# A change to a kernel

A Trainium2 kernel in raw Bass. Each change is traced through the code before it is run; then its result is given, and at the end why.

## The inputs

From the reference program:

~~~python
kernel_name = 'mk_adj_preln_d1_adj_r2_5f6166'
_drawn_inputs = setup_inputs
def setup_inputs(seed: int=0):
    np.random.seed(seed)
    _w = jnp.asarray
    def _rec_inputs():
        import jax
        import jax.numpy as jnp
        _gk = jax.random.key(seed)
        x = 7.22e-05 + 1 * jax.random.normal(jax.random.fold_in(_gk, 1), (64, 128, 1024), jnp.float32)
        _a = jax.random.bernoulli(jax.random.fold_in(_gk, 2), 0.03125, (128, 128))
        _a = jnp.logical_or(_a, jnp.swapaxes(_a, -1, -2))
        _a = jnp.logical_or(_a, jnp.eye(128, dtype=bool))
        _af = _a.astype(jnp.float32)
        _af = _af * jax.random.uniform(jax.random.fold_in(_gk, 3), (128, 128), jnp.float32, 0.05, 0.27663)
        adj = _af
        return (x, adj)
    x, adj = _rec_inputs()
    def _L0_gnn_setup():
        import jax, jax.numpy as jnp
        import numpy as np
        N, B, T = (1024, 16, 128)
        key = jax.random.key(seed)
        k1, k2, k3, k4 = jax.random.split(key, 4)
        x = jax.random.normal(k1, (B, T, N), dtype=jnp.float32)
        weight = jax.random.normal(k2, (T, T), dtype=jnp.float32) * (1.0 / np.sqrt(T))
        bias = jax.random.normal(k3, (T,), dtype=jnp.float32) * 0.01
        u = jax.random.uniform(k4, (N * N, 2), dtype=jnp.float32, minval=1e-06, maxval=1.0 - 1e-06)
        gumbel = -jnp.log(-jnp.log(u))
        return {'x': x, 'weight': weight, 'bias': bias, 'gumbel': gumbel}
    _L0_gnn_all = _L0_gnn_setup()
    _L0_gnn_in = {k: v for k, v in _L0_gnn_all.items() if k in ('bias', 'gumbel')}
    del _L0_gnn_all
    return {'x': x, 'adj': adj, 'L0_gnn_bias': _L0_gnn_in['bias'], 'L0_gnn_gumbel': _L0_gnn_in['gumbel']}
def setup_inputs(seed=0):
    import zlib
    import numpy as np
    out = dict(_drawn_inputs(seed))
    spreads = {}
    factors = {'L0_gnn_bias': 6.683, 'L0_gnn_gumbel': 5.902}
    for name, (base, spread) in spreads.items():
        noise = np.random.default_rng([zlib.crc32(name.encode()), seed]).standard_normal(out[name].shape)
        drawn = base * np.exp(spread * noise) if base else spread * noise
        out[name] = jnp.asarray(drawn.astype(out[name].dtype))
    for name, factor in factors.items():
        out[name] = (out[name] * factor).astype(out[name].dtype)
    return out
~~~

## The kernel

This version passes the check below. Parts that the changes do not touch are left out, as marked.

~~~python
from contextlib import ExitStack
import concourse.bass as bass
from concourse import mybir
ALU = mybir.AluOpType
ACT = mybir.ActivationFunctionType
AX_X = mybir.AxisListType.X
F32 = mybir.dt.float32
F16 = mybir.dt.float16
P = 128
BODY1 = 16
KEPT = (0, 8)
KEEP_AFTER = (4, 11)
NORM_GROUPS = tuple((j, 2) for j in range(0, BODY1, 2))
LAST_GROUPS = NORM_GROUPS[:-1] + ((BODY1 - 2, 1), (BODY1 - 1, 1))
POOLED = (1, 3, 6)
BODY = 8
RESIDENT = 0
GUMBEL_SLOTS = 7
POOL_MARGINS = 6
EPS = 1e-5
NORM_MIN = 1e-12
TINY = 1e-30
COMMON_SCALE = 0.125
W_SCALE = 1024.0
Y_SCALE = 256.0
A_SCALE = 2.0 ** 14
Q_MIN = 1e-6
def gnn_kernel(nc, x, adj, bias, gumbel, out):
    B, T, N = x.shape
    C = N // P
    H = 512
    TRIPS1, TRIPS = B // BODY1, B // BODY
    NG, HS = len(NORM_GROUPS), 8
    PAIRS = BODY // 2
    HC = C // 2
    NK, QC = len(KEPT), 2
# ... lines 37 to 39 left out
    with ExitStack() as ctx:
        def sb(name, shape, dt=F32):
            return ctx.enter_context(nc.sbuf_tensor(name, shape, dt))
        def sem(name):
            return ctx.enter_context(nc.semaphore(name))
        xring = sb("xring", [P, BODY, N])
        hring = sb("hring", [P, 5, N])
        ybuf = sb("ybuf", [P, 7, N])
        zbuf = sb("zbuf", [P, 4, N])
        obuf = sb("obuf", [P, 4, N])
# ... lines 50 to 58 left out
        w_unit = sb("w_unit", [P, P])
# ... lines 60 to 94 left out
        sq = zbuf[:, 2, :]
        x1 = ([xring[:, k, :] for k in range(8)] + [ybuf[:, k, :] for k in range(7)] + [obuf[:, 0, :]])
        gum7 = a16[:, :, :, :, :].bitcast(F32).rearrange("p k m c n -> p (k m c n)").rearrange(
            "p (r n) -> p r n", r=GUMBEL_SLOTS)
        gum = [gum7[:, k, :] for k in range(GUMBEL_SLOTS)] + [
            obuf[:, 2:4, :].rearrange("p a n -> p (a n)")]
        g0, g1 = ([g.rearrange("p (d g) -> p g d", g=2)[:, k, :] for g in gum] for k in (0, 1))
        margin = g0
        h1 = [hring[:, k, :] for k in range(4)] + [zbuf[:, k, :] for k in (1, 2, 3)] + [obuf[:, 1, :]]
        def tile16(half, mat, k):
            return a16[:, half, mat, 2 * k:2 * k + 2, :].rearrange("p c n -> p (c n)")
        sim_flat = xring[:, 4:8, :].rearrange("p a n -> p (a n)")
        sim_start = [sum(C - 1 - m for m in range(k)) * P for k in range(C)]
        def sim_copy(k, c):
            a = sim_start[k] + (c - k - 1) * P
            return sim_flat[:, a:a + P]
        masked = [tile16(half, mat, k) for half, mat in ((0, 5), (1, 5), (1, 3), (1, 4)) for k in (0, 1)]
        count16 = [tile16(c // 4, 1 + c // 2 % 2, c % 2) for c in range(C)]
        squares = a16[:, 0, 0, :, :].bitcast(F32).rearrange("p c n -> p (c n)")
        first_h = {4: hring[:, 0, :], 5: hring[:, 1, :]}
        rows_hi, rows_lo = xring[:, 4:8, :], xring[:, 0:4, :]
        spare = hring[:, 3:5, :].rearrange("p a (b n) -> p (a b) n", b=2)
        side = hring[:, 3, 0:H]
        x_first = {j: obuf[:, j % 4, :] for j in range(2, BODY)}
        z = zbuf[:, :, :].rearrange("p a (b n) -> p (a b) n", b=2)
        y16 = ybuf[:, :, :].bitcast(F16).rearrange("p a n -> p (a n)").rearrange(
            "p (q k u n) -> p q k u n", q=2, k=2, u=7)
        h32 = hring[:, 2, :]
        h16 = [hring[:, k, :].bitcast(F16).rearrange("p (k n) -> p k n", k=2) for k in (0, 1)]
        o = [[obuf[:, 2 * q + b, :] for b in (0, 1)] for q in (0, 1)]
        LO, HI = slice(0, H), slice(H, N)
        ps = ctx.enter_context(nc.psum_tensor("ps", [P, 8, H], F32))
        pair = [ps[:, 2 * k:2 * k + 2, :].rearrange("p a n -> p (a n)") for k in range(4)]
        ps_avg = pair[0]
        ps_xw1 = pair[1]
        ps_w = ps[:, 7, :]
        ps_back = [ps[:, g % 2, g // 2 * QC * P:(g // 2 + 1) * QC * P] for g in range(C // QC)]
        ps_sim = [pair[k] for k in (2, 0, 1, 3)] * 2
        ps_sym = [pair[k] for k in (2, 0, 1, 3)]
        ps_com = [pair[2], pair[0]]
        ps_diag = pair[1]
        ps_top = [ps[:, 6, :], ps[:, 0, :]]
        ps_q = pair[2]
        ps_a, ps_b, ps_d = ([ps[:, 3 * q + k, :] for q in (0, 1)] for k in range(3))
        ps_xw2 = pair[3]
        FIRST_OUT = ((0, LO, ps_a[0]), (1, LO, ps_b[0]), (0, HI, ps_d[0]), (1, HI, ps_a[1]))
        s_consts = sem("consts_loaded")
        s_bias = sem("bias_loaded")
        s_x1 = [sem(f"x1_loaded{j}") for j in range(BODY1)]
        s_gum = [sem(f"gumbel_loaded{k}") for k in range(C)]
        s_x2 = [sem(f"x2_loaded{j}") for j in range(BODY)]
        s_store = [sem(f"stored{k}") for k in range(4)]
        s_ident = sem("ident_built")
# ... lines 148 to 192 left out
        s_cnt = sem("top_count_read")
        s_k0 = sem("k0_ready")
        s_kap = sem("kappa_chain")
        s_wout = sem("w_out_ready")
        s_e = sem("root_ready")
        s_a32 = sem("a32_ready")
        s_t = sem("t_ready")
        s_ahi = sem("a_high_ready")
        s_alo = sem("a_low_ready")
        s_xf = {j: sem(f"x_first_loaded{j}") for j in range(2, BODY)}
        s_first = sem("first_pair_block_read")
        s_fh = sem("first_h_ready")
        s_spill = sem("xw_of_batch_4_stored")
        s_h32 = sem("h32_ready")
        s_hhi = sem("h_high_ready")
        s_hlo = sem("h_low_ready")
        s_xw2 = sem("xw2_ready")
        s_z = sem("z_ready")
        s_zs = sem("z_sums_ready")
        s_yhi = sem("y_high_ready")
        s_y = sem("y_ready")
        s_mm = sem("product_ready")
        s_v = sem("partial_sum_read")
        s_c = sem("block_read")
        s_out = sem("out_ready")
        s_xbias = sem("last_x_with_bias")
        s_end = sem("last_half_ready")
        block = ctx.enter_context(nc.Block())
        def before(i, j):
            return sum(k not in EARLY for k in range(1, j)) if isinstance(i, int) and i == 0 else (
                (BODY - 1) * i + j - 1 - len(EARLY))
        ALL_NORMS = NG * TRIPS1 + len(LAST_GROUPS)
        parts = [p5[:, 24 * k:24 * k + 24].rearrange("p (b k) -> p b k", b=2) for k in range(len(POOLED))]
# ... lines 226 to 232 left out
        def pooled(i, g):
            return g == POOLED[0] or g in POOLED and not (isinstance(i, int) and i == TRIPS1 - 1)
        def plain(i, q):
            if isinstance(i, int) and i == TRIPS1 - 1:
                return plain3[{0: 0, 2: 1, 3: 0, 4: 2, 5: 1, 6: 0}[q]]
            rank = [k for k in range(NG) if k not in POOLED].index(q)
            return plain3[2 if rank == NG - len(POOLED) - 1 else rank % 2]
        def moments_before(g, i):
            return sum(n for k, (_, n) in enumerate(groups_of(i)[:g]) if not pooled(i, k))
        def chain_before(g, i):
            return sum(13 if pooled(i, k) else 3 for k in range(g))
        MOMENTS, CHAIN = BODY1 - 2 * len(POOLED), 3 * NG + 10 * len(POOLED)
        def groups_of(i):
            return LAST_GROUPS if isinstance(i, int) and i == TRIPS1 - 1 else NORM_GROUPS
        def norm_group(j, i=0):
            return [a + n > j for a, n in groups_of(i)].index(True)
        GROUPS = ((0, 2), (2, 1), (3, 2), (5, 2))
        A12 = 6
        EARLY = (1, 4, 5)
        FIRST, SECOND = (0, A12, 1, 2), (3, 4, 5, 6)
        @block.sync
        def _(sp):
            for q in s_store:
                sp.sem_inc(q, 16)
            sp.dma_start(w[:], adj).then_inc(s_consts, 16)
            sp.dma_start(x1[0], x[0]).then_inc(s_x1[0], 16)
            sp.dma_start(x1[1], x[1]).then_inc(s_x1[1], 16)
            sp.dma_start(bias_sb[:], bias_col).then_inc(s_bias, 16)
            for j in range(2, BODY1):
                sp.dma_start(x1[j], x[j]).then_inc(s_x1[j], 16)
            def load1(i, j):
                sp.wait_ge(s_h, BODY1 * (i - 1) + j + 1)
                sp.dma_start(x1[j], x[BODY1 * i + j]).then_inc(s_x1[j], 16)
            def load_gumbel(c):
                sp.dma_start(gum[c], gumbel_rows[c]).then_inc(s_gum[c], 16)
            with sp.Fori(1, TRIPS1 - 1) as i:
                for j in range(BODY1):
                    load1(i, j)
            for j in range(BODY1):
                load1(TRIPS1 - 1, j)
            for c in range(C):
                load_gumbel(c)
            sp.wait_ge(s_adj, C)
            for j in range(2, BODY):
                if j > 5:
                    sp.wait_ge(s_hhi, j - 5)
                sp.dma_start(x_first[j], x[j]).then_inc(s_xf[j], 16)
            sp.wait_ge(s_t, 4)
            for j in (0, 1, 2, 3):
                sp.dma_start(xring[:, j, :], x[j]).then_inc(s_x2[j], 16)
            sp.wait_ge(s_alo, 11)
            for j in (4, 5, 6, 7):
                sp.dma_start(xring[:, j, :], x[j]).then_inc(s_x2[j], 16)
            def store_and_reload(i, j, more):
                sp.wait_ge(s_out, BODY * i + j + 1)
                sp.dma_start(out[BODY * i + j], o[j // 2 % 2][j % 2]).then_inc(s_store[j % 4], 16)
                if more:
                    sp.dma_start(xring[:, j, :], x[BODY * (i + 1) + j]).then_inc(s_x2[j], 16)
            with sp.Fori(0, TRIPS - 1) as i:
                for j in range(BODY):
                    store_and_reload(i, j, True)
            for j in range(BODY - 2):
                store_and_reload(TRIPS - 1, j, False)
            sp.wait_ge(s_end, 1)
            sp.dma_start(out[B - 1][:, HI], o[1][1][:, HI]).then_inc(s_store[3], 16)
            store_and_reload(TRIPS - 1, BODY - 2, False)
            sp.wait_ge(s_end, 2)
            sp.dma_start(out[B - 1][:, LO], o[1][1][:, LO]).then_inc(s_store[3], 16)
            for k, q in enumerate(s_store):
                sp.wait_ge(q, 16 * (B // 4 + (2 if k == 3 else 1)))
        @block.gpsimd
        def _(pool):
# ... lines 305 to 389 left out
            def z_sums(r):
                pool.wait_ge(s_z, 2 * r + 2)
                pool.wait_ge(s_y, 4 * r + 4)
                nc.gpsimd.tensor_tensor(z[:, 4, :], z[:, 0, :], z[:, 3, :], ALU.add).then_inc(s_zs, 1)
                pool.wait_ge(s_zs, 4 * r + 1)
                nc.gpsimd.tensor_tensor(z[:, 5, :], z[:, 4, :], z[:, 1, :], ALU.subtract).then_inc(s_zs, 1)
                nc.gpsimd.tensor_tensor(z[:, 6, :], z[:, 1, :], z[:, 0, :], ALU.subtract).then_inc(s_zs, 1)
                pool.wait_ge(s_zs, 4 * r + 2)
                nc.gpsimd.tensor_tensor(z[:, 7, :], z[:, 2, :], z[:, 5, :], ALU.subtract).then_inc(s_zs, 1)
            def roots(n, a, b):
                pool.wait_ge(s_degmin, 2 * n + 2)
                nc.gpsimd.tensor_tensor(q_raw[:, a:b], degree_min[:, a:b], neg_quarter[:, a:b],
                                        ALU.pow).then_inc(s_qraw, 1)
# ... lines 403 to 411 left out
        def _(act):
            def relu1(i, j):
                act.wait_ge(s_norm, NG * (i + 1) + norm_group(j, i) + 1)
                last = (j + BODY1 - HS) % BODY1
                trip = i + 1 if j >= HS else i
                act.wait_ge(s_hpe, BODY1 * trip + last + 1)
                t = BODY1 * i + j
                nc.scalar.activation(h1[j % HS], x1[j], ACT.Relu, bias=nbias[:, bass.ds(t, 1)],
                                     scale=rstd[:, bass.ds(t, 1)]).then_inc(s_h, 1)
            def keep(n):
                act.wait_ge(s_xw1, n + 1)
                nc.scalar.activation(xw_res[:, bass.ds(n, 1), :].rearrange("p a n -> p (a n)"),
                                     ps_xw1, ACT.Copy).then_inc(s_xw1used, 1)
            act.wait_ge(s_wchain, 5)
            nc.scalar.activation(w_unit[:], w_inv[:], ACT.Copy).then_inc(s_w, 1)
            act.sem_inc(s_xw1used, 1)
            act.sem_inc(s_v, 3)
            def relus(i):
                for j in range(BODY1):
                    relu1(i, j)
                    if j in KEEP_AFTER and not (isinstance(i, int) and j == KEEP_AFTER[1]):
                        keep(NK * i + KEEP_AFTER.index(j))
# ... lines 434 to 436 left out
            def relu2_wide(i, q, b):
                i, q = i + q // PAIRS, q % PAIRS
                j = 2 * q + b
                n = (BODY - 1) * i + j - 1
                first = isinstance(i, int) and i == 0 and j in x_first
                src = x_first[j] if first else xring[:, j, :]
                if first:
                    act.wait_ge(s_xf[j], 16)
                else:
                    act.wait_ge(s_x2[j], 16 * (i + 1))
                act.wait_ge(s_hlo, before(i, j) + 1)
                back = (3 if q == 1 else 2) if b == 0 else (1 if q == 0 else 2)
                act.wait_ge(s_xw2, n + 3 - back)
                t = BODY * i + j
                nc.scalar.activation(h32, src, ACT.Relu, bias=nbias[:, bass.ds(t, 1)],
                                     scale=rstd[:, bass.ds(t, 1)]).then_inc(s_h32, 1)
            def relu2_high(i, q, b):
                i, q = i + q // PAIRS, q % PAIRS
                j = 2 * q + b
                first = isinstance(i, int) and i == 0 and j in x_first
                src = x_first[j] if first else xring[:, j, :]
                t = BODY * i + j
                nc.scalar.activation(h16[b][:, 0, :], src, ACT.Relu, bias=nbias[:, bass.ds(t, 1)],
                                     scale=rstd[:, bass.ds(t, 1)]).then_inc(s_hhi, 1)
            def relu2(i, q, b):
                if 2 * (q % PAIRS) + b != RESIDENT:
                    relu2_wide(i, q, b)
                    relu2_high(i, q, b)
            def z_of(i, q, b):
                i, q = i + q // PAIRS, q % PAIRS
                j, r = 2 * q + b, PAIRS * i + q
                if b == 0:
                    act.wait_ge(s_y, 4 * r + 4)
                if isinstance(i, int) and i == 0 and j == EARLY[1]:
                    src = xw_res[:, 0:1, :].rearrange("p a (m n) -> p (a m) n", m=2)
                elif j == RESIDENT:
                    src = xw_res[:, bass.ds(i, 1), :].rearrange("p a (m n) -> p (a m) n", m=2)
                else:
                    act.wait_ge(s_xw2, (BODY - 1) * i + j + 2)
                    src = ps_xw2.rearrange("p (m n) -> p m n", m=2)
                dst = z[:, 1:3, :] if b == 0 else z[:, 0:4:3, :]
                nc.scalar.activation(dst, src, ACT.Copy, scale=Y_SCALE / W_SCALE).then_inc(s_z, 1)
            def y_high_first(u):
                act.wait_ge(s_z, 2)
                nc.scalar.activation(y16[:, 0, 0, u, :], z[:, (u + 1) % 4, :], ACT.Copy).then_inc(s_yhi, 1)
            def y_high(i, q, g):
                i, q = i + q // PAIRS, q % PAIRS
                r = PAIRS * i + q
                if g == 0:
                    act.wait_ge(s_z, 2 * r + 1)
                    act.wait_ge(s_mm, 7 * (r + 1))
                elif g == 1:
                    act.wait_ge(s_z, 2 * r + 2)
                else:
                    act.wait_ge(s_zs, 4 * r + 2 * g - 2)
                a, n = GROUPS[g]
                nc.scalar.activation(y16[:, q % 2, 0, a:a + n, :], z[:, a + 1:a + 1 + n, :],
                                     ACT.Copy).then_inc(s_yhi, 1)
            def partial(i, q, k):
                r = PAIRS * i + q
                later = isinstance(r, int) and r == 2
                if k == 0 and later:
                    act.wait_ge(s_alo, 12)
                elif k == (2 if later else 0):
                    act.wait_ge(s_store[2 * (q % 2)], 16 * ((PAIRS // 2) * i + q // 2 + 1))
                    act.wait_ge(s_store[2 * (q % 2) + 1], 16 * ((PAIRS // 2) * i + q // 2 + 1))
                if k == 1:
                    act.wait_ge(s_c, 4 * r + 6)
                made = (1, 3, 4) if isinstance(r, int) and r == 1 else (1, 2, 3)
                act.wait_ge(s_mm, 14 + 7 * r + made[k])
                dst = (side if later else o[q % 2][0][:, 0:H], p5[:], o[q % 2][0][:, H:N])[k]
                src = (ps_b, ps_d, ps_b)[k][q % 2]
                nc.scalar.activation(dst, src, ACT.Identity, bias=bias_sb[:, 0:1],
                                     scale=w_out[:, 0:1]).then_inc(s_v, 1)
            def act_pair(i, q, ahead1, ahead2):
# ... lines 512 to 524 left out
                if ahead1:
                    y_high(i, q + 1, 2)
                    y_high(i, q + 1, 3)
            def copied(c):
                act.wait_ge(s_com, c + 1)
                nc.scalar.activation(count16[c][:, (c + 1) * P:], ps_com[c % 2][:, (c + 1) * P:],
                                     ACT.Copy).then_inc(s_copy, 1)
            def relu_first(j):
                act.wait_ge(s_xf[j], 16)
                act.wait_ge(s_xw2, j)
                nc.scalar.activation(first_h[j], x_first[j], ACT.Relu, bias=nbias[:, j:j + 1],
                                     scale=rstd[:, j:j + 1]).then_inc(s_fh, 1)
            for g in range(C // QC):
                if g == 0:
                    act.wait_ge(s_havg, TRIPS1)
                elif g == HC // QC:
                    act.wait_ge(s_hpe, BODY1 * (TRIPS1 + 1))
                m = slice(g * QC * P, (g + 1) * QC * P)
# ... lines 543 to 549 left out
            for c in range(C - 1):
# ... lines 551 to 553 left out
                                     ACT.Copy).then_inc(s_simcopy, 1)
                if c == 1:
                    z_of(0, 0, 0)
                elif 2 <= c <= 5:
                    y_high_first(c - 2)
            for c in range(0, C, 2):
                act.wait_ge(s_sym, c + 1)
                nc.scalar.activation(nmask[:, c, :], ps_sym[c % 4], ACT.Sign,
                                     accum_out=row_count[:, c:c + 1]).then_inc(s_mask[0], 1)
            relu2(0, 1, 0)
            copied(0)
            relu2(0, 1, 1)
            copied(1)
            z_of(0, 1, 0)
            y_high(0, 1, 0)
            copied(2)
            z_of(0, 1, 1)
            y_high(0, 1, 1)
            copied(3)
            relu_first(4)
            copied(4)
            y_high(0, 1, 2)
            copied(5)
            y_high(0, 1, 3)
            copied(6)
            relu_first(5)
            act.wait_ge(s_xw2, 6)
            nc.scalar.activation(xw_res[:, 0, :], ps_xw2, ACT.Copy).then_inc(s_spill, 1)
            def square(rows, k, half, c):
                if k == 0 and half == 0 and c == 0:
                    act.wait_ge(s_kap, 3)
                act.wait_ge(s_e, C * k + HC * half + c + 1)
                r = rows[:, c, half * H:(half + 1) * H]
                nc.scalar.activation(r, r, ACT.Square, scale=kappa[:, 0:1]).then_inc(s_a32, 1)
            def high(mat, src):
                nc.scalar.activation(a16[:, 0, mat, :, :], src, ACT.Copy).then_inc(s_ahi, 1)
            def first_out(n):
                b, m, bank = FIRST_OUT[n]
                act.wait_ge(s_mm, 14 + 4 + n)
                nc.scalar.activation(o[0][b][:, m], bank, ACT.Identity, bias=bias_sb[:, 0:1],
                                     scale=w_out[:, 0:1]).then_inc(s_first, 1)
# ... lines 595 to 604 left out
            act.wait_ge(s_bias, 16)
            act.wait_ge(s_fh, 2)
            first_out(0)
            first_out(1)
            relu2(0, 3, 0)
            act.wait_ge(s_t, 1)
            high(3, spare)
            first_out(2)
            first_out(3)
            act.wait_ge(s_t, 2)
            high(4, rows_hi[:, :, LO])
            relu2_wide(0, 3, 1)
            act.wait_ge(s_hhi, 3)
            partial(0, 1, 0)
            relu2_high(0, 3, 1)
            partial(0, 1, 1)
            act.wait_ge(s_t, 3)
            high(5, rows_hi[:, :, HI])
            partial(0, 1, 2)
            act.wait_ge(s_t, 4)
            act.wait_ge(s_mm, 14 + 3)
            high(6, spare)
# ... lines 627 to 637 left out
            for q in range(PAIRS):
                act_pair(TRIPS - 1, q, q + 1 < PAIRS, q + 2 < PAIRS)
        @block.tensor
        def _(pe):
            pe.sem_inc(s_hpe, BODY1)
# ... lines 643 to 646 left out
            nc.tensor.matmul(ps_w[:, 0:P], ones[:], w_abs, start=True, stop=True)
            nc.tensor.matmul(ps_w[:, P:P + 1], w_abs, ones[:, 0:1], start=True, stop=True,
                             skip_group_check=True).then_inc(s_wsum, 1)
            for m in range(2):
                nc.tensor.matmul(ps_avg[:, m * H:m * H + P], zeros[:], ones[:], start=True, stop=True,
                                 skip_group_check=True)
            def stay_awake(dst, n, start=True):
                for _ in range(n):
                    nc.tensor.matmul(dst, zeros[:], ones[:], start=start, stop=True, skip_group_check=True)
            pe.wait_ge(s_w, 1)
            def kept(i, j):
                h = h1[j % HS]
                pe.wait_ge(s_h, BODY1 * i + j + 1)
                pe.wait_ge(s_xw1used, NK * i + KEPT.index(j) + 1)
                for c in range(C):
                    mm = nc.tensor.matmul(ps_xw1[:, c * P:(c + 1) * P], h[:, c * P:(c + 1) * P], w_unit[:],
                                          start=True, stop=True, skip_group_check=True)
                mm.then_inc(s_xw1, 1)
            def turned_sums(i):
                for j in range(BODY1):
                    h = h1[j % HS]
                    if j in KEPT and not (isinstance(i, int) and i > 0 and j == KEPT[1]):
                        kept(i, j)
                    pe.wait_ge(s_h, BODY1 * i + j + 1)
                    if j == 1 and isinstance(i, int) and i == 0:
                        for c in range(C):
                            mm = nc.tensor.matmul(ps_xw2[:, c * P:(c + 1) * P], h[:, c * P:(c + 1) * P], w_unit[:],
                                                  start=True, stop=True, skip_group_check=True)
                        mm.then_inc(s_xw2, 1)
                    for c in range(C):
                        mm = nc.tensor.matmul(ps_avg[:, c * P:(c + 1) * P], h[:, c * P:(c + 1) * P], ident[:],
                                              start=False, stop=True, is_transpose=True, skip_group_check=True)
                        if j == BODY1 - 1 and c == HC - 1:
                            mm.then_inc(s_havg, 1)
                    mm.then_inc(s_hpe, 1)
            turned_sums(0)
            with pe.Fori(1, TRIPS1 - 1) as i:
                turned_sums(i)
            turned_sums(TRIPS1 - 1)
            kept(TRIPS1 - 1, KEPT[1])
            def first_xw(j):
                pe.wait_ge(s_fh, EARLY.index(j))
                for c in range(C):
                    mm = nc.tensor.matmul(ps_xw2[:, c * P:(c + 1) * P], first_h[j][:, c * P:(c + 1) * P], w_unit[:],
                                          start=True, stop=True, skip_group_check=True)
                return mm
            def sim_part(c, a, b):
                return nc.tensor.matmul(ps_sim[c][:, a:b], xn[:, c * P:(c + 1) * P], xn[:, a:b], start=True, stop=True,
                                        skip_group_check=True)
            def sim_direct(c):
                if c == 2:
                    pe.wait_ge(s_xw1used, NK * TRIPS1 + 1)
                elif c == 3:
                    pe.wait_ge(s_z, 1)
                elif c >= 4:
                    pe.wait_ge(s_adj, c - 3)
                for m in range(2):
                    a, b = max(c * P, m * H), (m + 1) * H
                    if a < b:
                        sim_part(c, a, b)
            def turned_back(g):
                pe.wait_ge(s_xnT, g + 1)
                if g >= 2:
                    pe.wait_ge(s_xn, g - 1)
                for k in range(QC):
                    c = g * QC + k
                    mm = nc.tensor.transpose(ps_back[g][:, k * P:(k + 1) * P], xnT[:, c * P:(c + 1) * P], ident[:])
                mm.then_inc(s_back, 1)
            def first_row(g):
                pe.wait_ge(s_xn, g + 1)
                return sim_part(0, g * QC * P, (g + 1) * QC * P)
            stay_awake(ps[:, 5, 0:P], 2)
            turned_back(0)
            stay_awake(ps[:, 5, 0:P], 2)
            turned_back(1)
            first_row(0)
            turned_back(2)
            first_row(1)
            turned_back(3)
            first_row(2)
            first_row(3).then_inc(s_sim, 1)
            sim_direct(1)
            for c in range(1, C):
                pe.wait_ge(s_simcopy, c)
                for k in range(c):
                    mm = nc.tensor.transpose(ps_sim[c][:, k * P:(k + 1) * P], sim_copy(k, c), ident[:])
                mm.then_inc(s_sim, 1)
                if c + 1 < C:
                    sim_direct(c + 1)
            def sym_start(c):
                if c % 2 == 0:
                    for m in (LO, HI):
                        nc.tensor.matmul(ps_sym[c % 4][:, m], ident16[:], adjm[:, c, m], start=True, stop=False,
                                         skip_group_check=True)
                nc.tensor.matmul(ps_sym[c % 4][:, c * P:(c + 1) * P], ident16[:], ident16[:],
                                 start=(c % 2 == 1), stop=False, skip_group_check=True)
            def sym_part(c, k):
                return nc.tensor.matmul(ps_sym[c % 4][:, k * P:(k + 1) * P], adjm[:, k, c * P:(c + 1) * P], ident16[:],
                                        start=(c % 2 == 1 and k == (0 if c >= HC else HC)), stop=True, skip_group_check=True)
# ... lines 746 to 764 left out
            def turn(n):
                pe.wait_ge(s_colmax, n + 1)
                nc.tensor.transpose(ps_top[n][0:1, 0:P], col2[:, n:n + 1], ident[:]).then_inc(s_topT, 1)
            def spread(n):
                pe.wait_ge(s_top, n + 1)
                nc.tensor.matmul(ps_top[n][:, P:P + 1], ones[0:1, :], top[:, n:n + 1], start=True, stop=True,
                                 skip_group_check=True).then_inc(s_topb, 1)
            def xw_of(i, q, b):
                i, q = i + q // PAIRS, q % PAIRS
                j = 2 * q + b
                if j == RESIDENT:
                    return
                pe.wait_ge(s_hlo, before(i, j) + 2)
                if isinstance(i, int) and i == 0 and j == 2:
                    pe.wait_ge(s_w16, 2)
                pe.wait_ge(s_z, BODY * i + j)
                if isinstance(i, int) and i == 0 and j == 2:
                    pe.wait_ge(s_cnt, 1)
                for c in range(C):
                    for hk, wk in ((0, 0), (0, 1), (1, 0)):
                        mm = nc.tensor.matmul(ps_xw2[:, c * P:(c + 1) * P], h16[b][:, hk, c * P:(c + 1) * P],
                                              w16[:, wk, :], start=(hk == wk == 0), stop=(hk == 1),
                                              skip_group_check=True)
                mm.then_inc(s_xw2, 1)
            pe.wait_ge(s_mask[0], 3)
            pe.wait_ge(s_mask[1], 3)
            def counted(c):
                if c >= 2:
                    pe.wait_ge(s_m, c - 1)
                for k in range(C):
# ... lines 795 to 797 left out
                    for m in (0, 1):
                        a, b = max(c * P, m * H), (m + 1) * H
                        if a < b:
                            mm = nc.tensor.matmul(ps_com[c % 2][:, a:b], nmask[:, k, c * P:(c + 1) * P],
                                                  nmask[:, k, a:b], start=(k == 0), stop=(k == C - 1),
                                                  skip_group_check=True)
                return mm
            def mirrored(c):
                pe.wait_ge(s_copy, c)
                for k in range(c):
                    mm = nc.tensor.matmul(ps_com[c % 2][:, k * P:(k + 1) * P], count16[k][:, c * P:(c + 1) * P],
                                          ident16[:], start=True, stop=True, skip_group_check=True)
                return mm
            def squared(c, half):
                pe.wait_ge(s_m, c + 1 + (half if c == C - 1 else 0))
                for k in range(half * HC, (half + 1) * HC):
                    mk = masked[c][:, k * P:(k + 1) * P]
                    mm = nc.tensor.matmul(ps_diag[:, k * P:(k + 1) * P], mk, mk, start=(c == 0 and k % HC == 0),
                                          stop=(c == C - 1), skip_group_check=True)
                return mm
            counted(0).then_inc(s_com, 1)
            turn(0)
            for c in range(1, C):
                counted(c)
                if c >= 2:
                    for half in (0, 1):
                        squared(c - 2, half)
                mirrored(c).then_inc(s_com, 1)
                if c == 1:
                    spread(0)
                    xw_of(0, 1, 0)
                if c == 2:
                    xw_of(0, 1, 1)
            for half in (0, 1):
                squared(C - 2, half)
            for half in (0, 1):
                squared(C - 1, half).then_inc(s_diag, 1)
            pe.wait_ge(s_z, 4)
            first_xw(4).then_inc(s_xw2, 1)
            stay_awake(ps[:, 1, 0:P], 2)
            def q_row(half):
                for c in range(half * HC, (half + 1) * HC):
                    mm = nc.tensor.matmul(ps_q[:, c * P:(c + 1) * P], qf[:, c:c + 1].broadcast_to([P, P]), ident[:],
                                          start=True, stop=True, skip_group_check=True)
                mm.then_inc(s_qrow, 1)
# ... lines 843 to 848 left out
            pe.wait_ge(s_spill, 1)
            first_xw(5).then_inc(s_xw2, 1)
            pe.wait_ge(s_ahi, 1)
            stay_awake(ps[:, 1, 0:P], 4)
            def product(q, u, mat, bank, start):
                for c in range(HC):
                    for yk, ak in ((0, 0), (0, 1), (1, 0)):
                        mm = nc.tensor.matmul(bank[q % 2], y16[:, q % 2, yk, u, c * P:(c + 1) * P],
                                              a16[:, ak, mat, c, :], start=(start and c == yk == ak == 0),
                                              stop=(c == HC - 1 and yk == 1), skip_group_check=True)
                mm.then_inc(s_mm, 1)
# ... lines 860 to 875 left out
            def second_pair():
                def made(mat):
                    pe.wait_ge(s_alo, 9 + SECOND.index(mat))
                pe.wait_ge(s_y, 9)
                pe.wait_ge(s_c, 8)
# ... lines 881 to 931 left out
        def _(dve):
# ... lines 933 to 936 left out
            def stats_of(i, q):
# ... lines 938 to 940 left out
                for j in (2 * q, 2 * q + 1):
                    dve.wait_ge(s_x1[j], 16 * (i + 1))
                    to = parts[POOLED.index(q)][:, j % 2, :] if by_pool else plain(i, q)[:, j % 2, :]
                    for m in range(2):
                        nc.vector.bn_stats(to[:, 6 * m:6 * m + 6],
                                           x1[j][:, m * H:(m + 1) * H]).then_inc(s_bn4 if by_pool else s_bn, 1)
                if not by_pool:
                    dve.wait_ge(s_norm, NG * i + q + 1)
# ... lines 949 to 958 left out
            dve.wait_ge(s_wchain, 3)
            nc.vector.reciprocal(w_unit[:], w_inv[:]).then_inc(s_wchain, 1)
            dve.wait_ge(s_wchain, 4)
            nc.vector.scalar_tensor_tensor(out=w_inv[:], in0=w_unit[:], scalar=W_SCALE, in1=w[:], op0=ALU.mult,
# ... lines 963 to 975 left out
                dve.wait_ge(s_norm, NG * TRIPS1)
                dve.wait_ge(s_bn, 2 * (MOMENTS * (TRIPS1 - 1) + j - 1))
                nc.vector.bn_aggr(moments[:, j, :], stats[:, j % 4, :]).then_inc(s_mom, 1)
            def margin_of(c):
                dve.wait_ge(s_gum[c], 16)
                nc.vector.tensor_tensor(margin[c], g1[c], g0[c], ALU.subtract).then_inc(s_margin, 1)
            dve.wait_ge(s_norm, ALL_NORMS)
            for c in range(C - POOL_MARGINS):
                margin_of(c)
            def squares_of(g):
                dve.wait_ge(s_ST, g + 1)
                for c in range(g * QC, (g + 1) * QC):
                    m = slice(c * P, (c + 1) * P)
                    nc.vector.scalar_tensor_tensor(out=sq[:, m], in0=ST[:, m], scalar=1.0 / B ** 2, in1=ST[:, m],
                                                   op0=ALU.mult, op1=ALU.mult,
                                                   accum_out=norm2[:, c:c + 1]).then_inc(s_n2, 1)
                dve.wait_ge(s_n2, (g + 1) * QC)
                cols = slice(g * QC, (g + 1) * QC)
                nc.vector.tensor_scalar(norm2[:, cols], norm2[:, cols], NORM_MIN ** 2, None, ALU.max).then_inc(s_n2s, 1)
            def scaled(g):
                dve.wait_ge(s_rn, g + 1)
                m = slice(g * QC * P, (g + 1) * QC * P)
                by_chunk = rnorm[:, g * QC:(g + 1) * QC].rearrange("p (c o) -> p c o", o=1).broadcast_to([P, QC, P])
                nc.vector.scalar_tensor_tensor(out=xnT[:, m].rearrange("p (c n) -> p c n", c=QC),
                                               in0=ST[:, m].rearrange("p (c n) -> p c n", c=QC), scalar=1.0 / B,
                                               in1=by_chunk, op0=ALU.mult, op1=ALU.mult).then_inc(s_xnT, 1)
# ... lines 1002 to 1029 left out
            def top_of(n):
                dve.wait_ge(s_topT, n + 1)
                nc.vector.tensor_reduce(top[:, n:n + 1], ps_top[n][0:1, 0:P], AX_X, ALU.max).then_inc(s_top, 1)
            def h_low(i, q, b):
                i, q = i + q // PAIRS, q % PAIRS
                j = 2 * q + b
                if j == RESIDENT:
                    return
                n = before(i, j)
                dve.wait_ge(s_h32, n + 1)
                dve.wait_ge(s_hhi, n + 1)
                nc.vector.tensor_tensor(h16[b][:, 1, :], h32, h16[b][:, 0, :], ALU.subtract).then_inc(s_hlo, 1)
            for c in range(C):
# ... lines 1043 to 1045 left out
            def y_low(i, q, g):
                i, q = i + q // PAIRS, q % PAIRS
                dve.wait_ge(s_yhi, 4 * (PAIRS * i + q) + g + 1)
                a, n = GROUPS[g]
                nc.vector.tensor_tensor(y16[:, q % 2, 1, a:a + n, :], z[:, a + 1:a + 1 + n, :],
                                        y16[:, q % 2, 0, a:a + n, :], ALU.subtract).then_inc(s_y, 1)
            def mask(c, m=slice(0, N)):
                dve.wait_ge(s_com, c + 1)
                if c < C - 1:
                    dve.wait_ge(s_copy, c + 1)
                nc.vector.scalar_tensor_tensor(out=masked[c][:, m], in0=ps_com[c % 2][:, m], scalar=COMMON_SCALE,
                                               in1=adjm[:, c, m], op0=ALU.mult, op1=ALU.mult).then_inc(s_m, 1)
            def degree_of(c):
                dve.wait_ge(s_diag, c // HC + 1)
                m = slice(c * P, (c + 1) * P)
                nc.vector.scalar_tensor_tensor(out=squares[:, m], in0=ps_diag[:, m], scalar=1.0, in1=ident[:],
                                               op0=ALU.mult, op1=ALU.mult,
                                               accum_out=degree[:, c:c + 1]).then_inc(s_deg, 1)
            def bound(n, a, b):
                dve.wait_ge(s_deg, b)
                nc.vector.tensor_scalar(degree_min[:, a:b], degree[:, a:b], TINY, None, ALU.max).then_inc(s_degmin, 1)
                nc.vector.tensor_scalar(has_deg[:, a:b], degree[:, a:b], 0.0, None, ALU.is_gt).then_inc(s_degmin, 1)
            def root(n, a, b):
                dve.wait_ge(s_degmin, 2 * n + 2)
                dve.wait_ge(s_qraw, n + 1)
                nc.vector.tensor_tensor(qf[:, a:b], q_raw[:, a:b], has_deg[:, a:b], ALU.mult).then_inc(s_q, 1)
            h_low(0, 1, 0)
            dve.wait_ge(s_edge, C)
            top_of(0)
            mask(0)
            dve.wait_ge(s_topb, 1)
            nc.vector.tensor_scalar(k0[:, 0:1], ps_top[0][:, P:P + 1], COMMON_SCALE, None, ALU.mult).then_inc(s_cnt, 1)
            dve.wait_ge(s_cnt, 1)
            nc.vector.tensor_scalar(w_count[:, 0:1], w_sum[:, 0:1], k0[:, 0:1], 1.0 / (A_SCALE * Y_SCALE), ALU.mult,
                                    ALU.mult).then_inc(s_cnt, 1)
            h_low(0, 1, 1)
            mask(1)
            y_low(0, 1, 0)
            mask(2)
            mask(3)
            y_low(0, 1, 1)
            mask(4)
            y_low(0, 1, 2)
            mask(5)
            mask(6)
# ... lines 1091 to 1103 left out
            def rooted(rows, k, half, c):
                e, m = HC * k + c, (LO, HI)[half]
                nc.vector.scalar_tensor_tensor(out=rows[:, c, m], in0=masked[e][:, m], scalar=qf[:, e:e + 1],
                                               in1=ps_q[:, m], op0=ALU.mult, op1=ALU.mult).then_inc(s_e, 1)
            def low_part(k, mat, rows, half, part):
                a, b = 2 * part, 2 * part + 2
                dve.wait_ge(s_ahi, 2 * k + part + 1)
                nc.vector.tensor_tensor(a16[:, 1, mat, a:b, :], rows[:, a:b, half * H:(half + 1) * H],
                                        a16[:, 0, mat, a:b, :], ALU.subtract).then_inc(s_alo, 1)
            def low(n, mat, src):
                dve.wait_ge(s_ahi, n + 5)
                nc.vector.tensor_tensor(a16[:, 1, mat, :, :], src, a16[:, 0, mat, :, :],
                                        ALU.subtract).then_inc(s_alo, 1)
# ... lines 1117 to 1134 left out
            def rooted_two(rows, k, half, part):
                rooted(rows, k, half, 2 * part)
                rooted(rows, k, half, 2 * part + 1)
# ... lines 1138 to 1155 left out
            nc.vector.tensor_tensor(rows_hi[:, :, LO], rows_lo[:, :, HI], spare, ALU.subtract).then_inc(s_t, 1)
            h_low(0, 3, 0)
            low(4, 3, spare)
            low(5, 4, rows_hi[:, :, LO])
# ... lines 1160 to 1167 left out
            def upper0(i, q):
                r, ob = PAIRS * i + q, o[q % 2][0]
                dve.wait_ge(s_mm, 14 + 7 * r + (5 if isinstance(r, int) and r == 1 else 4))
                dve.wait_ge(s_v, 3 * r + 3)
                nc.vector.scalar_tensor_tensor(out=ob[:, HI], in0=ps_d[q % 2], scalar=w_out[:, 0:1], in1=ob[:, HI],
                                               op0=ALU.mult, op1=ALU.add).then_inc(s_c, 1)
            def upper1(i, q):
                r, ob = PAIRS * i + q, o[q % 2][1]
                if isinstance(r, int) and r == 1:
                    dve.wait_ge(s_hhi, 4)
                dve.wait_ge(s_mm, 14 + 7 * r + (6 if isinstance(r, int) and r == 1 else 5))
                dve.wait_ge(s_v, 3 * r + 2)
                nc.vector.scalar_tensor_tensor(out=ob[:, HI], in0=ps_b[q % 2], scalar=w_out[:, 0:1], in1=p5[:],
                                               op0=ALU.mult, op1=ALU.add).then_inc(s_c, 1)
            def add_x(i, q, b):
                j, ob = 2 * q + b, o[q % 2][b]
                if j >= 2 or not isinstance(i, int) or i > 0:
                    dve.wait_ge(s_c, 8 + 4 * (PAIRS * i + q) + 3 + b)
                else:
                    dve.wait_ge(s_first, 3 + b)
                dve.wait_ge(s_x2[j], 16 * (i + 1))
                nc.vector.tensor_tensor(ob, ob, xring[:, j, :], ALU.add).then_inc(s_out, 1)
            def lower0(i, q):
                r, ob = PAIRS * i + q, o[q % 2][0]
                part = side if isinstance(r, int) and r == 2 else ob[:, LO]
                dve.wait_ge(s_mm, 14 + 7 * r + 6)
                nc.vector.scalar_tensor_tensor(out=ob[:, LO], in0=ps_a[q % 2], scalar=w_out[:, 0:1], in1=part,
                                               op0=ALU.mult, op1=ALU.add).then_inc(s_c, 1)
            def lower1(i, q):
                r, ob = PAIRS * i + q, o[q % 2][1]
                dve.wait_ge(s_mm, 14 + 7 * r + 7)
                nc.vector.tensor_scalar(ob[:, LO], ps_b[q % 2], w_out[:, 0:1], bias_sb[:, 0:1], ALU.mult,
                                        ALU.add).then_inc(s_c, 1)
# ... lines 1201 to 1243 left out
            last, xl, ob = TRIPS * PAIRS - 1, xring[:, BODY - 1, :], o[1][1]
            dve.wait_ge(s_hhi, before(TRIPS - 1, BODY - 1) + 1)
            dve.wait_ge(s_x2[BODY - 1], 16 * TRIPS)
            nc.vector.tensor_scalar(xl[:, LO], xl[:, LO], bias_sb[:, 0:1], None, ALU.add).then_inc(s_xbias, 1)
            upper0(TRIPS - 1, PAIRS - 1)
# ... lines 1249 to 1257 left out
_INS = ["x", "adj", "L0_gnn_bias", "L0_gnn_gumbel"]
_OUTS = [((64, 128, 1024), "float32")]
def kernel(**inputs):
# ... lines 1261 to 1266 left out
    for name in _INS:
        a = _np.ascontiguousarray(inputs[name])
        arrays[f"in_{name}_dram"] = a
        args.append(nc.dram_tensor(f"in_{name}_dram", a.shape, _mybir.dt.from_np(a.dtype), kind="ExternalInput").ap())
    for i, (shape, dtype) in enumerate(_OUTS):
        dt = _mybir.dt.from_np(_np.dtype(dtype))
        args.append(nc.dram_tensor(f"out_{i}_dram", shape, dt, kind="ExternalOutput").ap())
# ... lines 1274 to 1278 left out
~~~

## The check

Each version is built for the chip and then run in the instruction-level simulator with its race detector on. The run must end, and the outputs must be finite and agree with the reference within bounds. A version can fail by a data race, a semaphore race, a deadlock, NaN or inf, wrong values, a read of memory that it has not written, or a refusal by the build. The simulator fills memory that was never written with NaN and refuses most reads of bytes that still belong to an earlier tile. The race detector takes semaphore waits and drains, with what follows from them, as order. Queue order serves between TensorE's matmuls and transposes, except in the row-tile case below; on another engine it does not order a compute instruction's write after an earlier compute instruction's read, whatever the distance. It also counts as data races, when nothing orders them, two engines on one PSUM bank and 32-partition quadrant, reads included; two matmuls from different row tiles of one tiling mode into one bank and quadrant; and two Pool instructions in which different Q7 cores both read or both write the same 16 partitions, the cores being counted from each operand's start partition. A wait on an engine's compute instruction covers its earlier compute instructions. Most reads of SBUF or PSUM bytes last written under another tensor's name are refused, padding included.

## Change 1, to the kernel above

~~~diff
--- before.py
+++ after.py
@@ -115,7 +115,8 @@
         rows_hi, rows_lo = xring[:, 4:8, :], xring[:, 0:4, :]
         spare = hring[:, 3:5, :].rearrange("p a (b n) -> p (a b) n", b=2)
         side = hring[:, 3, 0:H]
-        x_first = {j: obuf[:, j % 4, :] for j in range(2, BODY)}
+        x_first = {j: obuf[:, j % 4, :] for j in range(3, BODY)}
+        xw_second = hring[:, 4, :]
         z = zbuf[:, :, :].rearrange("p a (b n) -> p (a b) n", b=2)
         y16 = ybuf[:, :, :].bitcast(F16).rearrange("p a n -> p (a n)").rearrange(
             "p (q k u n) -> p q k u n", q=2, k=2, u=7)
@@ -133,6 +134,7 @@
         ps_sym = [pair[k] for k in (2, 0, 1, 3)]
         ps_com = [pair[2], pair[0]]
         ps_diag = pair[1]
+        ps_second = pair[2]
         ps_top = [ps[:, 6, :], ps[:, 0, :]]
         ps_q = pair[2]
         ps_a, ps_b, ps_d = ([ps[:, 3 * q + k, :] for q in (0, 1)] for k in range(3))
@@ -199,7 +201,7 @@
         s_t = sem("t_ready")
         s_ahi = sem("a_high_ready")
         s_alo = sem("a_low_ready")
-        s_xf = {j: sem(f"x_first_loaded{j}") for j in range(2, BODY)}
+        s_xf = {j: sem(f"x_first_loaded{j}") for j in range(3, BODY)}
         s_first = sem("first_pair_block_read")
         s_fh = sem("first_h_ready")
         s_spill = sem("xw_of_batch_4_stored")
@@ -207,6 +209,7 @@
         s_hhi = sem("h_high_ready")
         s_hlo = sem("h_low_ready")
         s_xw2 = sem("xw2_ready")
+        s_second = sem("xw_of_batch_2_in_sbuf")
         s_z = sem("z_ready")
         s_zs = sem("z_sums_ready")
         s_yhi = sem("y_high_ready")
@@ -248,7 +251,7 @@
             return [a + n > j for a, n in groups_of(i)].index(True)
         GROUPS = ((0, 2), (2, 1), (3, 2), (5, 2))
         A12 = 6
-        EARLY = (1, 4, 5)
+        EARLY = (1, 2, 4, 5)
         FIRST, SECOND = (0, A12, 1, 2), (3, 4, 5, 6)
         @block.sync
         def _(sp):
@@ -273,9 +276,9 @@
             for c in range(C):
                 load_gumbel(c)
             sp.wait_ge(s_adj, C)
-            for j in range(2, BODY):
-                if j > 5:
-                    sp.wait_ge(s_hhi, j - 5)
+            for j in range(3, BODY):
+                if j == BODY - 1:
+                    sp.wait_ge(s_hhi, 1)
                 sp.dma_start(x_first[j], x[j]).then_inc(s_xf[j], 16)
             sp.wait_ge(s_t, 4)
             for j in (0, 1, 2, 3):
@@ -467,8 +470,11 @@
                 j, r = 2 * q + b, PAIRS * i + q
                 if b == 0:
                     act.wait_ge(s_y, 4 * r + 4)
-                if isinstance(i, int) and i == 0 and j == EARLY[1]:
+                if isinstance(i, int) and i == 0 and j == 4:
                     src = xw_res[:, 0:1, :].rearrange("p a (m n) -> p (a m) n", m=2)
+                elif isinstance(i, int) and i == 0 and j == 2:
+                    act.wait_ge(s_second, 1)
+                    src = xw_second.rearrange("p (m n) -> p m n", m=2)
                 elif j == RESIDENT:
                     src = xw_res[:, bass.ds(i, 1), :].rearrange("p a (m n) -> p (a m) n", m=2)
                 else:
@@ -560,12 +566,11 @@
                 act.wait_ge(s_sym, c + 1)
                 nc.scalar.activation(nmask[:, c, :], ps_sym[c % 4], ACT.Sign,
                                      accum_out=row_count[:, c:c + 1]).then_inc(s_mask[0], 1)
-            relu2(0, 1, 0)
+            relu2(0, 1, 1)
             copied(0)
-            relu2(0, 1, 1)
-            copied(1)
             z_of(0, 1, 0)
             y_high(0, 1, 0)
+            copied(1)
             copied(2)
             z_of(0, 1, 1)
             y_high(0, 1, 1)
@@ -614,7 +619,7 @@
             act.wait_ge(s_t, 2)
             high(4, rows_hi[:, :, LO])
             relu2_wide(0, 3, 1)
-            act.wait_ge(s_hhi, 3)
+            act.wait_ge(s_hhi, before(0, 6) + 1)
             partial(0, 1, 0)
             relu2_high(0, 3, 1)
             partial(0, 1, 1)
@@ -668,9 +673,10 @@
                     if j in KEPT and not (isinstance(i, int) and i > 0 and j == KEPT[1]):
                         kept(i, j)
                     pe.wait_ge(s_h, BODY1 * i + j + 1)
-                    if j == 1 and isinstance(i, int) and i == 0:
+                    if j in (1, 2) and isinstance(i, int) and i == 0:
+                        first = ps_xw2 if j == 1 else ps_second
                         for c in range(C):
-                            mm = nc.tensor.matmul(ps_xw2[:, c * P:(c + 1) * P], h[:, c * P:(c + 1) * P], w_unit[:],
+                            mm = nc.tensor.matmul(first[:, c * P:(c + 1) * P], h[:, c * P:(c + 1) * P], w_unit[:],
                                                   start=True, stop=True, skip_group_check=True)
                         mm.then_inc(s_xw2, 1)
                     for c in range(C):
@@ -685,7 +691,7 @@
             turned_sums(TRIPS1 - 1)
             kept(TRIPS1 - 1, KEPT[1])
             def first_xw(j):
-                pe.wait_ge(s_fh, EARLY.index(j))
+                pe.wait_ge(s_fh, j - 3)
                 for c in range(C):
                     mm = nc.tensor.matmul(ps_xw2[:, c * P:(c + 1) * P], first_h[j][:, c * P:(c + 1) * P], w_unit[:],
                                           start=True, stop=True, skip_group_check=True)
@@ -715,6 +721,7 @@
             def first_row(g):
                 pe.wait_ge(s_xn, g + 1)
                 return sim_part(0, g * QC * P, (g + 1) * QC * P)
+            pe.wait_ge(s_second, 1)
             stay_awake(ps[:, 5, 0:P], 2)
             turned_back(0)
             stay_awake(ps[:, 5, 0:P], 2)
@@ -775,10 +782,10 @@
                 if j == RESIDENT:
                     return
                 pe.wait_ge(s_hlo, before(i, j) + 2)
-                if isinstance(i, int) and i == 0 and j == 2:
+                if isinstance(i, int) and i == 0 and j == 3:
                     pe.wait_ge(s_w16, 2)
                 pe.wait_ge(s_z, BODY * i + j)
-                if isinstance(i, int) and i == 0 and j == 2:
+                if isinstance(i, int) and i == 0 and j == 3:
                     pe.wait_ge(s_cnt, 1)
                 for c in range(C):
                     for hk, wk in ((0, 0), (0, 1), (1, 0)):
@@ -825,7 +832,6 @@
                 mirrored(c).then_inc(s_com, 1)
                 if c == 1:
                     spread(0)
-                    xw_of(0, 1, 0)
                 if c == 2:
                     xw_of(0, 1, 1)
             for half in (0, 1):
@@ -982,6 +988,8 @@
             dve.wait_ge(s_norm, ALL_NORMS)
             for c in range(C - POOL_MARGINS):
                 margin_of(c)
+            dve.wait_ge(s_xw2, 4)
+            nc.vector.tensor_copy(xw_second, ps_second).then_inc(s_second, 1)
             def squares_of(g):
                 dve.wait_ge(s_ST, g + 1)
                 for c in range(g * QC, (g + 1) * QC):
@@ -1069,7 +1077,7 @@
                 dve.wait_ge(s_degmin, 2 * n + 2)
                 dve.wait_ge(s_qraw, n + 1)
                 nc.vector.tensor_tensor(qf[:, a:b], q_raw[:, a:b], has_deg[:, a:b], ALU.mult).then_inc(s_q, 1)
-            h_low(0, 1, 0)
+            h_low(0, 1, 1)
             dve.wait_ge(s_edge, C)
             top_of(0)
             mask(0)
@@ -1078,7 +1086,6 @@
             dve.wait_ge(s_cnt, 1)
             nc.vector.tensor_scalar(w_count[:, 0:1], w_sum[:, 0:1], k0[:, 0:1], 1.0 / (A_SCALE * Y_SCALE), ALU.mult,
                                     ALU.mult).then_inc(s_cnt, 1)
-            h_low(0, 1, 1)
             mask(1)
             y_low(0, 1, 0)
             mask(2)
@@ -1174,7 +1181,7 @@
             def upper1(i, q):
                 r, ob = PAIRS * i + q, o[q % 2][1]
                 if isinstance(r, int) and r == 1:
-                    dve.wait_ge(s_hhi, 4)
+                    dve.wait_ge(s_hhi, before(0, BODY - 1) + 1)
                 dve.wait_ge(s_mm, 14 + 7 * r + (6 if isinstance(r, int) and r == 1 else 5))
                 dve.wait_ge(s_v, 3 * r + 2)
                 nc.vector.scalar_tensor_tensor(out=ob[:, HI], in0=ps_b[q % 2], scalar=w_out[:, 0:1], in1=p5[:],
~~~

### Trace

1. Hunks in order.
 - Aliases: `x_first` loses j=2; `xw_second = hring[:, 4, :]`; `ps_second = pair[2]` (banks 4, 5).
 - Semaphores: `s_xf[2]` goes, `s_second` comes.
 - `EARLY = (1, 2, 4, 5)`, which feeds `before`.
 - Sync: loads j=3..7, one `s_hhi` wait at j=7.
 - `z_of`: new j=2 source; `EARLY[1]` becomes 4.
 - ACT: `relu2(0,1,0)` removed, `z_of(0,1,0)` and `y_high(0,1,0)` ahead of `copied(1)`; the `partial` guard is recomputed.
 - PE: `turned_sums(0)` also makes batch 2; `first_xw` waits j-3; wait on `s_second`; `xw_of` guards move to j=3; `xw_of(0,1,0)` removed.
 - DVE: `tensor_copy(xw_second, ps_second)`; `h_low(0,1,0)` replaced by `h_low(0,1,1)`; the `upper1` guard is recomputed.

2. Numbering of `s_xw2`. The old `first_xw(5)` followed `s_spill`, which followed `act.wait_ge(s_xw2, 6)`. `z_of` wants j+2. An initial 2 (line left out) fits all of these: batch 1 gives 3, 2 gives 4, 3 gives 5, 4 gives 6, 5 gives 7. The new code increments once for j=1 and once for j=2 in `turned_sums(0)`, then 3, 4 and 5 follow, so the numbers stay the same. DVE's `wait_ge(s_xw2, 4)` means batch 2's matmuls are complete.

3. `before` by hand. Now before(0,3)=0, before(0,6)=1, before(0,7)=2 and before(1,1)=7+0-4=3. Trip 0 makes wide batches 3, 6 and 7, three in all, so this agrees. For a middle trip, before(i,j) rises by 7 per trip, matching seven wide batches. `h_low` increments `s_hlo` per wide batch over an initial 1 (`xw_of` waits before+2), so j=3 waits 2, which `h_low(0,1,1)` gives. The guards on x_first[6] and [7] become `s_hhi` 2 and 3, the highs of 6 and 7, formerly 3 and 4. Both follow.

4. Sync loads. Slots of `obuf`: 3→3, 4→0, 5→1, 6→2, 7→3. Could batch 6 overwrite a live slot 2? Its earlier tenant x_first[2] is gone, and gumbel slot 7 was already released under `wait_ge(s_adj, C)`, as for the former batch 2 load. Batch 7 reuses batch 3's slot after `s_hhi` 1, the high of batch 3, which also covers ACT's earlier wide read. Closed.

5. Operands of the new product. PE waits `s_h` 3, reads `h1[2]` and `w_unit`, and writes banks 4 and 5. The transposes use `pair[0]`, the kept products `pair[1]`, batch 1 `pair[3]`. The Trainium skill's PSUM page says a first matmul clears bits only in its own bank and quadrants, so the running sums in banks 0 and 1 keep theirs. `h1[2]` is released by `s_hpe`, whose increment comes after these matmuls, and PE matmuls complete in order. The scale is `W_SCALE` through `w_unit`, as for batch 1, and `z_of` removes it.

6. Who next touches banks 4 and 5? `stay_awake(ps[:, 5, ...])`, then `ps_sim[0]`. Both stand behind `pe.wait_ge(s_second, 1)`, attached to the DVE copy. No bank conflict. The copy is fp32 PSUM to SBUF on DVE, a legal form.

7. Can that PE wait lock? DVE must pass `s_norm` at ALL_NORMS, `s_gum[0]`, `s_gum[1]` and `s_xw2` 4. Gumbel loads follow the last x loads, which need only `s_h`; ACT's relus need `s_hpe`, which PE has incremented inside `turned_sums`. PE has issued all of that before the new wait. No cycle.

8. `s_second` is incremented once and waited at 1 by PE and ACT. `z_of(0,1,0)` waits it before reading `xw_second`. One semaphore left, one arrived.

9. Is `hring[:, 4, :]` free from the copy until `z_of(0,1,0)`? `h1` uses slots 0 to 3 only, `h32` slot 2, `h16` slots 0 and 1, `side` slot 3. `spare` covers slots 3 and 4; printed uses of it come at `s_t`, downstream of `s_a32` from ACT's `square`, later on ACT than `z_of(0,1,0)`. Its first writer is left out, as are lines 60 to 94, where `ST`, `xn` and `xnT` are named. No printed line puts another tenant in slot 4; this remains the open exposure.

10. ACT reorder. `z_of(0,1,0)` waits `s_y` 8, the lows of pair 0. Could these sit behind `copied(1)`? The printed DVE list from `h_low(0,1,1)` to `y_low(0,1,0)` holds none of them, so they are either earlier or in left-out lines. `y_high(0,1,0)` waits `s_mm` 14; first products are numbered from 14 (`14 + 4 + n`), so that is an initial value. It then waits `s_z` 3, given by the line before it.

11. PE across that. c=1: `mirrored(1)` needs `s_copy` 1, from `copied(0)`; `spread(0)` needs `s_top`. c=2: `counted(2)` needs `s_m` 1, from `mask(0)`; `mirrored(2)` needs `copied(1)`, behind `z_of(0,1,0)`, which needs nothing from PE at c=2. `xw_of(0,1,1)` then waits `s_hlo` 2, `s_w16` 2, `s_z` 3 and `s_cnt` 1. `s_cnt` 1 follows `spread(0)` at c=1. No cycle.

12. Banks 6 and 7 at that point: `ps_top[0]` is bank 6, read by DVE for `k0`. The `s_cnt` guard has moved to j=3, now the first writer there. `s_z` 3 also implies that batch 1 was read out of `ps_xw2`. Both old guards are kept.

13. `relu_first(4)` writes `hring[:, 0, :]` after `s_xf[4]` 16 and `s_xw2` 4, the latter now met early. Is the last reader done? It is the PE read of `h1[0]` in `kept(TRIPS1 - 1, 8)`. ACT has since waited on `s_sym` and `s_com`, later PE completions, so that read is covered. `first_xw(4)` and `first_xw(5)` wait `s_fh` 1 and 2 as before. Batch 6's overwrite of `h16[0]` waits `s_xw2` 6, batch 7's of `h16[1]` waits 7. Both hold.

14. Forecast. No printed count, bank or slot breaks. The riskiest access is the copy out of banks 4 and 5 into `hring[:, 4, :]`: its PSUM side is closed by `pe.wait_ge(s_second, 1)` and its reader by `act.wait_ge(s_second, 1)`. What remains is a possible hidden tenant of slot 4, which could show as a race or as wrong values. A pass is expected.

Verdict before the run: it passes the check (chance of passing: 77 in 100).

### Result

The version passed the check. It also gave the right result on a Trainium2 chip.

## Why change 1 passed

A near version failed with a data race:

~~~text
PsumBankConflict: PSUM bank conflict (core 0): DVE READ(ps) and the earlier PE WRITE(ps) both use PSUM bank 5, partitions 0-31, and nothing orders them: the earlier instruction is PE instruction #597 and engine DVE is only synchronized with PE instructions through #388.
Prior Instruction I-2649 :  PE Matmult out=[dt.float32@ps_set+2560:[[4096, 128], [1, 128]]] in=[dt.float32@ones_set:[[128, 128], [1, 128]], dt.float32@zeros_set:[[128, 128], [1, 128]]] start_tensor_calc=True stop_tensor_calc=True tile_size=(128, 128) tile_position=(0, 0) 
[cut]
~~~

From that version to this one:

~~~diff
--- before.py
+++ after.py
@@ -675,6 +675,7 @@
                     pe.wait_ge(s_h, BODY1 * i + j + 1)
                     if j in (1, 2) and isinstance(i, int) and i == 0:
+                        first = ps_xw2 if j == 1 else ps_second
                         for c in range(C):
-                            mm = nc.tensor.matmul((ps_xw2 if j == 1 else ps_second)[:, c * P:(c + 1) * P], h[:, c * P:(c + 1) * P], w_unit[:],
+                            mm = nc.tensor.matmul(first[:, c * P:(c + 1) * P], h[:, c * P:(c + 1) * P], w_unit[:],
                                                   start=True, stop=True, skip_group_check=True)
                         mm.then_inc(s_xw2, 1)
@@ -719,8 +720,7 @@
                 mm.then_inc(s_back, 1)
             def first_row(g):
-                if g == 0:
-                    pe.wait_ge(s_second, 1)
                 pe.wait_ge(s_xn, g + 1)
                 return sim_part(0, g * QC * P, (g + 1) * QC * P)
+            pe.wait_ge(s_second, 1)
             stay_awake(ps[:, 5, 0:P], 2)
             turned_back(0)
~~~

The weakest place is the tensor_copy on DVE that reads `ps_second`, which is `pair[2]`, banks 4 and 5. The next PE writer there is `stay_awake(ps[:, 5, 0:P], 2)`, a filler whose result nobody wants. The copy starts only after `dve.wait_ge(s_norm, ALL_NORMS)`, the two margins and `dve.wait_ge(s_xw2, 4)`, so PE may reach the filler first. In this version `pe.wait_ge(s_second, 1)` stands before the first `stay_awake`, so both filler calls and `ps_sim[0]` follow the copy.

In the near version that wait sat in `first_row`, under `if g == 0:`, after both filler calls. Its message names a PE matmul on `ones` and `zeros` at `ps_set+2560`, width 128. Since 2560 / 512 = 5, this is the start of bank 5, as `stay_awake` writes it. The DVE instruction is cut from the message; the copy is the likely one, being the read that the moved wait guards. The turns back use banks 0 and 1 only.

The deciding rule comes from the message: two engines on one PSUM bank and 32-partition quadrant must be ordered. The Trainium skill's PSUM page states the same, and says such a collision raises an error on trn2. The near version on a chip: not run.

The trace in hindsight. The forecast was right. Step 6 decided it: it names `stay_awake` as the next toucher of banks 4 and 5 and the wait in front of it. Step 7 closes the lock question that this early wait raises, and steps 11 to 13 recount correctly (`s_m` 1, `s_z` 3, `s_xw2` 6 and 7). One detail is wrong, without effect: step 10 puts the `s_mm` wait of `y_high` before its `s_z` wait, while the code waits `s_z` first. Step 2 inferred the initial 2 of `s_xw2`, and step 10 that of `s_mm`, from printed waits. Step 9 rested on left-out lines: the first writer of `spare` and any hidden tenant of `hring[:, 4, :]`. The pass settles, for this check, that nothing conflicts with slot 4 there. It also settles step 10's doubt over where pair 0's lows are issued: no deadlock arose.

To carry over. When a change parks a result in PSUM banks that were idle, list every later writer of those banks, dummy matmuls that keep TensorE busy included, and check that the wait on the reader stands before the first of them.
